# A change to a kernel

A Trainium2 kernel in raw Bass. Each change is traced through the code before it is run; then its result is given, and at the end why.

## The inputs

From the reference program:

~~~python
kernel_name = 'mk_xattn_ffn_d4_seqx_r8_5fcd25'
~~~

The reference program's inputs, by name, type and shape:

~~~text
x: float32 [8, 100, 128]
ctx_1024: float32 [8, 1444, 128]
mask_BxS2_bk0: bool [8, 1444]
mask_BxSxS2_if1: int32 [8, 100, 1444]
L0_xattn_Wq: float32 [128, 128]
L0_xattn_bq: float32 [128]
L0_xattn_Wkv: float32 [256, 128]
L0_xattn_bkv: float32 [256]
L0_xattn_gq: float32 [16, 8]
L0_xattn_gk: float32 [16, 8]
L0_xattn_Wo: float32 [128, 128]
L0_xattn_bo: float32 [128]
L0_ffn_gate_w: float32 [8, 128]
L0_ffn_w13_weight: float32 [8, 512, 128]
L0_ffn_w2_weight: float32 [8, 128, 256]
L1_xattn_Wq: float32 [128, 1024]
L1_xattn_Wk: float32 [128, 1024]
L1_xattn_Wv: float32 [128, 1024]
L1_xattn_Wo: float32 [1024, 128]
L1_ffn_Wq: float32 [128, 2560]
L1_ffn_Wkv: float32 [128, 5120]
L1_ffn_Ws: float32 [128, 40]
L1_ffn_Wd: float32 [128, 40]
L1_ffn_Wo: float32 [64, 640]
L2_xattn_Wq: float32 [128, 128]
L2_xattn_bq: float32 [128]
L2_xattn_Wk: float32 [128, 128]
L2_xattn_bk: float32 [128]
L2_xattn_Wv: float32 [128, 128]
L2_xattn_bv: float32 [128]
L2_xattn_Wo: float32 [128, 128]
L2_xattn_bo: float32 [128]
L2_ffn_gate_w: float32 [16, 128]
L2_ffn_w1: float32 [16, 128, 64]
L2_ffn_w3: float32 [16, 128, 64]
L2_ffn_w2: float32 [16, 64, 128]
L3_xattn_Wq: float32 [128, 128]
L3_xattn_bq: float32 [128]
L3_xattn_Wk: float32 [128, 128]
L3_xattn_bk: float32 [128]
L3_xattn_Wv: float32 [128, 128]
L3_xattn_bv: float32 [128]
L3_xattn_Wo: float32 [128, 128]
L3_xattn_bo: float32 [128]
L3_ffn_w_gate: float32 [128, 8]
L3_ffn_c_fc: float32 [8, 128, 384]
L3_ffn_c_proj: float32 [8, 192, 128]
~~~

## The kernel

This version passes the check below. Parts that the changes do not touch are left out, as marked.

~~~python
from contextlib import ExitStack
import concourse.bass as bass
from concourse import mybir
F32 = mybir.dt.float32
BF16 = mybir.dt.bfloat16
I32 = mybir.dt.int32
U8 = mybir.dt.uint8
ALU = mybir.AluOpType
ACT = mybir.ActivationFunctionType
AX = mybir.AxisListType.X
B = 8
T = 100
D = 128
S = 1444
H = 16
CT = 12
CW = 128
SP_ = CT * CW
NCH = 3
CH = 482
KN = NCH * CH
PAIRS = H // 2
DH = 8
GROUPS = 4
GH = H // GROUPS
GW = GH * T
VW = DH + 1
PARTS = 3
K_SEQ = (0, 1, 2, 0, 1, 0)
STACK = 6 * 16
BIAS_ROW = STACK
ROWS = BIAS_ROW + 3
PAD_ROW = 64
NEG = -float(2 ** 30)
LOWEST = -3.0e38
P_SLOTS = 8
SMALL = (0, 2, 3)
SLOTS = 4 * B
STEPS = GROUPS * CT
LEAD = 4
AHEAD = GH * NCH + LEAD
END = 1 << 30
MOE = {0: (8, 16, 8), 2: (16, 8, 4), 3: (8, 12, 6)}
CAPACITY = 512
SH, SE, SD, SK = 8, 5, 64, 3
SQ = SH * SE * SD
Z_HEADS = 5
def layer(s):
    return s // B
def elem(s):
    return s % B
KEYS_AT = {16: (15, 9, (1, 3, 5)), 17: (15, 40, (1, 7, 9)), 18: (16, 14, (1, 3, 5)), 19: (17, 0, (1, 3, 5))}
def key_lane(t):
    slot, first, _ = KEYS_AT.get(t, (t - 2, 0, None))
    return STEPS * slot + first
def key_steps(t):
    return (1, 2, 4) if t < 2 else KEYS_AT.get(t, (0, 0, (1, 4, 7)))[2]
def key_banks(t):
    return (6, 7, 6) if t < 2 else (6, 6, 6)
def norm_steps(t):
    return (14, 14, 16) if t < 2 else (16, 18, 20)
def side_at(t):
    return STEPS * (t - 1) if t else -2 * STEPS
def value_steps(t):
    return (24, 25, 26, 27) if t in (2 * B, 2 * B + 1) else (13, 16, 18, 20)
def value_banks(t):
    return (6, 7, 6, 7) if t in (2 * B, 2 * B + 1) else (6, 7, 7, 7)
def context_in(t):
    return ("ctxT_in2" if t == 2 * B + 1 else f"ctxT_in{t % 2}"), t
KEYED = [t for t in range(SLOTS) if layer(t) != 1]
def last_values(s):
    return "values", s, GROUPS - 1, CT - 1 if layer(s) == 1 else 2
UPS = {0: ((24, 6), (27, 7), (29, 6), (32, 7), (34, 6), (37, 7), (42, 7), (44, 6)),
       2: ((24, 6), (27, 7), (30, 6), (33, 7)),
       3: ((24, 6), (27, 7), (29, 6), (32, 7), (37, 6), (37, 7))}
DOWNS = {0: ((39, 6), (50, 7)), 2: ((36, 6), (39, 7), (41, 6), (44, 7)), 3: ((43, 6), (43, 7), (46, 6), (46, 7))}
HM = 6
def pieces(l, up, down):
    return sorted([(at + up, "up", i) for i, (at, _) in enumerate(UPS[l])] +
                  [(at + down, "down", k) for k, (at, _) in enumerate(DOWNS[l])])
def down_units(l):
    if l == 0:
        return [(4 * k + 3, [(e, [(2 * e, 0, 128), (2 * e + 1, 0, 128)]) for e in range(4 * k, 4 * k + 4)])
                for k in (0, 1)]
    if l == 2:
        return [(2 * k + 1, [(2 * m + s, [(m, 64 * s, 64)]) for m in range(4 * k, 4 * k + 4)])
                for k in (0, 1) for s in (0, 1)]
    return [(3 * k + 2, [(2 * m + s, [(3 * m + 2 * s, 0, 128), (3 * m + 1, 64 * s, 64)]) for m in (2 * k, 2 * k + 1)])
            for k in (0, 1) for s in (0, 1)]
LIFTED = (0, 1, 2, 3, 7, 17, 18, 19, 20, 21, 31, 40, 41, 42, 43, 44, 45, 46, 47)
def on_vector(s, k):
    return layer(s) == 1 and k not in LIFTED
class Marks:
    def __init__(self, nc, ctx, known):
        self.nc, self.ctx, self.known = nc, ctx, known
        self.sems, self.count, self.mark, self.unit = {}, {}, {}, {}
        self.units = {6: 0, 7: 0}
    def sem(self, name):
        if name not in self.sems:
            self.sems[name] = self.ctx.enter_context(self.nc.semaphore(name))
        return self.sems[name]
    def result(self):
        return dict(self.mark), dict(self.unit)
    def did(self, name, *key, by=1):
        self.count[name] = self.count.get(name, 0) + by
        self.mark[(name,) + key] = self.count[name]
        return self.sem(name), by
    def seen(self, name, *key):
        return self.sem(name), self.known[0][(name,) + key] if self.known else 1
    def so_far(self, name):
        return self.sem(name), self.count[name]
    def take(self, bank, *key):
        n = self.units[bank]
        self.units[bank] = n + 1
        self.unit[key] = (bank, n + 1)
        return n
    def filled(self, *key):
        return self.sem(f"fill{self.unit[key][0]}"), 1
    def full(self, *key):
        bank, n = self.known[1][key] if self.known else (6, 1)
        return self.sem(f"fill{bank}"), n
    def emptied(self, *key):
        bank, n = self.known[1][key] if self.known else (6, 1)
        return self.sem(f"read{bank}"), 1
    def empty(self, *key):
        bank, n = self.known[1][key] if self.known else (6, 1)
        return self.sem(f"read{bank}"), n
    def bank_of(self, *key):
        return self.known[1][key][0] if self.known else 6
def lane(jobs):
    for base, job in jobs:
        for at in job:
            yield base + at
class Weave:
    def __init__(self, *lanes):
        self.lanes = [[-END, g] for g in lanes]
    def run(self, step):
        for one in self.lanes:
            while one[0] <= step:
                one[0] = next(one[1], END)
def build(nc, a, known):
    with ExitStack() as ctx:
        st = Marks(nc, ctx, known)
        did, seen, so_far = st.did, st.seen, st.so_far
        filled, full, emptied, empty = st.filled, st.full, st.emptied, st.empty
        def sb(name, shape, dt=F32):
            return ctx.enter_context(nc.sbuf_tensor(name, shape, dt))
        ident = sb("ident", [128, 128])
        identb = sb("identb", [128, 128], BF16)
# ... lines 150 to 154 left out
        before = sb("before", [128, 128])
        earlier = sb("earlier", [128, 16, 16])
# ... lines 157 to 164 left out
        qt_odd = sb("qt_odd", [128, H * T])
# ... lines 166 to 191 left out
        KS = sb("KS", [128, PAIRS, SP_], BF16)
        qreg = sb("qreg", [128, 2, H * T + 128 - T], BF16)
        QS = [qreg[:, i, 0:H * T].rearrange("p (a n) -> p a n", a=PAIRS) for i in (0, 1)]
# ... lines 195 to 199 left out
        V = [vreg[0:CW, i, :].rearrange("p (c n) -> p c n", n=168) for i in (0, 1)]
        ctxN = [vreg[0:CW, i, 0:CT * D].rearrange("p (c n) -> p c n", n=D) for i in (0, 1)]
        P = sb("P", [128, P_SLOTS, GW])
        accP = sb("accP", [128, 2, GW])
        Osb = sb("Osb", [128, GW])
        oT = sb("oT", [128, 8 * T])
# ... lines 206 to 220 left out
        MZ = sb("MZ", [T, PAIRS, 2, 3], BF16)
# ... lines 222 to 250 left out
        absent = [early[0:T, SP_ + i * SP_ // 2:SP_ + (i + 1) * SP_ // 2].bitcast(BF16) for i in (0, 1)]
        masked = early[0:T, 2 * SP_:2 * SP_ + 2 * CH].rearrange("t (s n) -> t s n", s=2)
        mrow_in = qt_odd[0:B, 0:SP_ // 4]
        mrow = qt_odd[0:B, 512:512 + SP_ // 2].bitcast(BF16)
        bank = [ctx.enter_context(nc.psum_tensor(f"bank{i}", [128, 512], F32)) for i in range(8)]
        as_bf16 = [bank[i][:, :].bitcast(BF16) for i in range(8)]
        heads_ps = bank[5][0:T, 0:H * VW]
        wide_ps, sums_ps = bank[5][:, 0:2 * T], bank[5][:, 2 * T:4 * T]
        shift_small = as_bf16[5][STACK:ROWS, 400:400 + GW]
        def unit_ps(*key):
            return bank[st.bank_of(*key)]
        def unit_bf16(*key):
            return as_bf16[st.bank_of(*key)]
        def of_parity(ap, half, e):
            return ap.rearrange("p (j e q) -> p j e q", j=8, e=2)[:, 4 * half:4 * half + 4, e, :]
        scratch_k = [a["scratch_k"], nc.dram_tensor("scratch_odd", (128, PARTS, SP_), BF16, kind="Internal").ap()]
        def context_of(t):
            return wide_w[:, 0:2, :].rearrange("p a n -> p (a n)")[:, 0:SP_] if t == 2 * B + 1 else ctxT[t % 2][:, :]
# ... lines 269 to 271 left out
            def context(t):
                sp.dma_start(context_of(t), a["ctxT"][elem(t)]).then_inc(*did(*context_in(t), by=16))
            def load(n, l, sem):
                sp.dma_start(w[n, l], a[f"{n}{l}"]).then_inc(*did(sem, by=16))
            def keys_out(t):
                sp.wait_ge(*seen("k_parts", t))
                if t >= 2 and layer(t - 2) != 1:
                    for g in range(GROUPS):
                        sp.wait_ge(*seen(f"ks_in{g}", t - 2))
                sp.dma_start(scratch_k[t % 2][:, :, 0:KN], Kp).then_inc(*did("k_out", t, by=16))
# ... lines 282 to 297 left out
            def contexts():
                for t in range(2, SLOTS):
                    if t == 2 * B + 1:
                        continue
                    if layer(t - 2) == 1:
                        yield STEPS * (t - 1) + 1
                        sp.wait_ge(*seen("scores", t - 2, GROUPS - 1, CT - 1))
                    else:
                        yield STEPS * (t - 3) + max(value_steps(t - 2)) + 2
                        sp.wait_ge(*full("v", t - 2, 3))
                    context(t)
            def odd_context():
                yield STEPS * (2 * B - 2) + 20
                sp.wait_ge(*full("qt", 2 * B - 1, 3))
                context(2 * B + 1)
            def out_at(t):
                return key_lane(t) + (40 if layer(t) == 0 else 21)
            def key_stores():
                for t in KEYED:
                    yield out_at(t)
                    keys_out(t)
            def key_loads():
                for t in KEYED:
                    for g in range(GROUPS):
                        yield max(out_at(t) + 1, STEPS * (t - 1) + CT * (g + 1) if t and layer(t - 1) != 1 else -END)
                        keys_in(t, g)
# ... lines 324 to 345 left out
            def keyed_context():
                for t in range(B, 2 * B):
                    yield STEPS * (t - 1) + 5
                    sp.wait_ge(*seen(*last_values(t - 2)))
                    sp.dma_start(ctxN[t % 2], a["ctxN"][elem(t)]).then_inc(*did(f"ctxN_in{t % 2}", t, by=16))
            def switch_weights():
                for p in range(B, 2 * B):
                    yield STEPS * (p + 1) - 4
                    if p > B:
                        sp.wait_ge(*full("sw", p - 1, 3 * SE - 1))
                    sp.dma_start(swqv, a["swq"]).then_inc(*did("swqv_in", "q", p, by=16))
                    yield STEPS * (p + 1) + 23
                    sp.wait_ge(*full("sw", p, SE - 1))
                    sp.dma_start(swqv, a["swv"]).then_inc(*did("swqv_in", "v", p, by=16))
            def masks():
                for t in range(3 * B, SLOTS):
                    yield STEPS * (t - 2) + 12 if t > 3 * B else STEPS * (t - 1) - 12
                    if t == 3 * B:
                        sp.wait_ge(*full("y1", 2 * B - 1))
                    else:
                        sp.wait_ge(*seen("absent", t - 1))
                    sp.dma_start(mask_in, a["mask"][elem(t)]).then_inc(*did("mask_in", t, by=16))
            def results():
                for p in range(3 * B, SLOTS):
                    yield STEPS * (p + 2) - 2
                    sp.wait_ge(*seen("x_out", p))
                    sp.dma_start(a["out"][elem(p)], x[:, elem(p), :]).then_inc(*did("out_stored", by=16))
# ... lines 373 to 399 left out
            def power(name, s, ap, n):
                pool.tensor_tensor(ap, ap, half_power[0:T, 0:n], ALU.pow).then_inc(*did(name, s))
# ... lines 402 to 416 left out
            def context_bf16(t):
                yield 4
                pool.wait_ge(*seen(*context_in(t)))
                if t == B:
                    pool.wait_ge(*seen("k_out", B - 1))
                elif t >= B + 2:
                    pool.wait_ge(*seen("max_scores", t - 2, STEPS - 1))
                for n in range(4):
                    cols = slice(n * SP_ // 4, (n + 1) * SP_ // 4)
                    pool.tensor_copy(ctxTb[t % 2][:, cols], ctxT[t % 2][:, cols]).then_inc(*did("ctxTb", t, n))
                    yield 5 + n
            def ones_back(t):
                yield 6
                pool.wait_ge(*seen(*last_values(t - 2)))
                pool.memset(V[t % 2][:, :, DH:H * VW:VW], 1.0).then_inc(*did("v_ones", t))
                pool.wait_ge(*so_far("v_ones"))
                pool.wait_ge(*seen("max_scores", t - 2, STEPS - 1))
                pool.memset(qreg[STACK:, t % 2, :], 0.0).then_inc(*did("q_ones", t))
                pool.wait_ge(*so_far("q_ones"))
                pool.memset(qreg[STACK:ROWS, t % 2, :], 1.0).then_inc(*did("q_ones", t))
                pool.wait_ge(*so_far("q_ones"))
            def prepare(t):
                yield 2
                pool.wait_ge(*seen("ln_var_S", t))
                power("ln_rstd_S", t, rstd["S"][:, :], 1)
                if layer(t) == 0:
                    yield 10
                    pool.wait_ge(*seen("q_ms", t))
                    power("q_rms", t, qss[:, :], H)
# ... lines 446 to 477 left out
            def add_up(s, g, c):
                pool.wait_ge(*seen("exp", s, g, c))
                dst = accP[0:CW, g % 2, :]
                src = P[0:CW, (g * CT + c) % P_SLOTS, :]
                if c == 0:
                    if (s, g) > (B, 1):
                        pool.wait_ge(*seen("sums", s - (g < 2), (g - 2) % GROUPS))
                    pool.tensor_copy(dst, src).then_inc(*did("p_added", s, g, c))
                else:
                    pool.wait_ge(*seen("p_added", s, g, c - 1))
                    pool.tensor_tensor(dst, dst, src, ALU.add).then_inc(*did("p_added", s, g, c))
# ... lines 489 to 499 left out
        def _(pe):
            pe.wait_ge(*seen("first_in"))
            pe.wait_ge(*seen("setup"))
            def unit(at, *key):
                n = st.take(at, *key)
                if n:
                    pe.wait_ge(st.sem(f"read{at}"), n)
                return bank[at]
# ... lines 508 to 532 left out
            def values_in(t):
                yield min(value_steps(t))
                pe.wait_ge(*seen(f"weights_in{layer(t)}"))
                pe.wait_ge(*seen(*context_in(t)))
                for u in range(4):
                    yield value_steps(t)[u]
                    ps = unit(value_banks(t)[u], "v", t, u)
                    for c in range(3 * u, 3 * u + 3):
                        mm = pe.matmul(ps[0:CW, (c % 3) * 144:(c % 3) * 144 + 144],
                                       context_of(t)[:, c * CW:(c + 1) * CW], w["wv", layer(t)][:, :], start=True, stop=True)
                    mm.then_inc(*filled("v", t, u))
            def norm_T(n, s, at):
                ps = unit(at, "xnT", n, s)
                pe.wait_ge(*seen(f"xn_{n}", s))
                pe.transpose(ps[:, 0:T], xn[n][:, :], ident[0:T, 0:T]).then_inc(*filled("xnT", n, s))
# ... lines 548 to 667 left out
                def transposed(which, at):
                    src = sq if which == 0 else sk
                    ps = unit(at, "sT", p, which)
                    pe.wait_ge(*seen("expert_sum", p, which, SE - 1))
                    for c in range(4):
                        mm = pe.transpose(ps[:, c * T:(c + 1) * T], src[:, c * 128:(c + 1) * 128], ident[0:T, 0:T])
                    mm.then_inc(*filled("sT", p, which))
# ... lines 675 to 726 left out
                pe.wait_ge(*empty("zT", p))
                for c in range(3):
                    n = 128 if c < 2 else 64
                    mm = pe.matmul(ps[0:T, 0:D], szT[0:n, c * T:(c + 1) * T], swo[0:n, c, :],
                                   start=(c == 0), stop=(c == 2))
                mm.then_inc(*filled("y1", p))
            def max_scores(t, n):
                g, k = divmod(n, GH * NCH)
                i, ch = divmod(k, NCH)
                h = GH * g + i
                l = layer(t)
                if n == 0:
                    if t == 0:
                        pe.wait_ge(*seen("pool_setup"))
                        pe.wait_ge(*seen("const_in"))
                    if l == 1:
                        pe.wait_ge(*seen("qtb", t, 1))
                        pe.wait_ge(*seen("ctxTb", t, 3))
                    else:
                        pe.wait_ge(*empty("qs", t, 0))
                        pe.wait_ge(*empty("qs", t, 1))
                        if t in (2 * B, 2 * B + 1):
                            pe.wait_ge(*seen("q_ones", t))
                if k == 0 and l != 1:
                    pe.wait_ge(*seen(f"ks_in{g}", t))
                if (t, n) >= (0, 2):
                    pe.wait_ge(*seen("max_chunk", t - (n < 2), (n - 2) % STEPS))
                dst = bank[2 + n % 2][:, 0:CH]
                own = slice(h * T, h * T + 128)
                cols = slice(ch * CH, (ch + 1) * CH)
                if l == 1:
                    mm = pe.matmul(dst, qreg[:, t % 2, own], ctxTb[t % 2][:, cols], start=True, stop=True)
                else:
                    mm = pe.matmul(dst, qreg[0:BIAS_ROW + 1, t % 2, own], KS[0:BIAS_ROW + 1, h // 2, cols],
                                   start=True, stop=True)
                mm.then_inc(*did("max_scores", t, n))
            def shift_T(t, g):
                if g == 1:
                    if t and layer(t - 1) != 1:
                        pe.wait_ge(*seen("heads_taken", t - 1))
                    elif t:
                        pe.wait_ge(*seen("oT", t - 1, GROUPS - 1))
                elif layer(t if g else t - 1) == 1 and (t, g) != (B, 0):
                    pe.wait_ge(*(seen("oT", t, g - 2) if g else seen("oT", t - 1, GROUPS - 2)))
                pe.wait_ge(*seen("maxima", t, g))
                if layer(t) == 1:
                    dst = unit(7, "first_shift", t) if (t, g) == (B, 0) else bank[5]
                    for n in range(4):
                        mm = pe.matmul(dst[:, n * T:(n + 1) * T],
                                       MZ[:, 2 * g + n // 2, n % 2, 1 + n % 2:2 + n % 2].to_broadcast([T, 128]),
                                       identb[0:T, 0:T], start=True, stop=True, skip_group_check=True)
                    mm.then_inc(*(filled("first_shift", t) if (t, g) == (B, 0) else did("shift_ps", t, g)))
                    return
                for n in range(4):
                    mm = pe.transpose(shift_small[:, n * T:(n + 1) * T], MZ[:, 2 * g + n // 2, n % 2, :], identb[0:T, 0:T])
                mm.then_inc(*did("shift_ps", t, g))
            def scores(s, g, c):
                l = layer(s)
                t = g * CT + c
                if t == 0 and l == 1:
                    pe.wait_ge(*seen(*context_in(s)))
                    pe.wait_ge(*seen("qtb", s, 1))
                if t == 0 and l == 3:
                    pe.wait_ge(*seen("absent", s))
                    pe.wait_ge(*seen("eyes"))
                lifted = l == 1 and not on_vector(s, t)
                if (s, t) == (B, LIFTED[0]):
                    pe.wait_ge(*seen("lift_in"))
                if c == 0 and l != 1 or lifted and (c == 0 or on_vector(s, t - 1)):
                    pe.wait_ge(*seen("shift", s, g))
                if (s, t) >= (0, 2):
                    last, k = s - (t < 2), (t - 2) % STEPS
                    pe.wait_ge(*seen("shifted" if on_vector(last, k) else "exp", last, k // CT, k % CT))
                ps = bank[t % 2]
                cols = slice(c * CW, (c + 1) * CW)
                if l == 1:
                    mm = pe.matmul(ps[0:CW, 0:GW], ctxT[s % 2][:, cols], qt[s % 2][:, g * GW:(g + 1) * GW], start=True, stop=not lifted)
                    if lifted:
                        mm = pe.matmul(ps[0:CW, 0:GW], lift[:, int(c == CT - 1), :], lifts[:, g % 2, :], start=False, stop=True)
                else:
                    if l == 3:
                        pe.matmul(ps[0:CW, 0:GW], absent[s % 2][:, cols], eyes[0:T, :, :], start=True, stop=False)
                    for n in (0, 1):
                        mm = pe.matmul(ps[0:CW, 2 * T * n:2 * T * (n + 1)], KS[:, 2 * g + n, cols],
                                       QS[s % 2][:, 2 * g + n, :], start=(l != 3), stop=(l != 3 or n == 1))
                mm.then_inc(*did("scores", s, g, c))
            def values(s, g, u):
                pe.wait_ge(*seen("exp", s, g, 4 * u + 3))
                if u == 0:
                    if g:
                        pe.wait_ge(*seen("o_copied", s, g - 1))
                    elif s:
                        pe.wait_ge(*seen("o_copied", s - 1, GROUPS - 1))
                    if g == 0:
                        pe.wait_ge(*empty("v", s, 2))
                        pe.wait_ge(*empty("v", s, 3))
                        if s in (2 * B, 2 * B + 1):
                            pe.wait_ge(*seen("v_ones", s))
                for lo, hi, v0 in ((0, 3 * T, 0), (3 * T, GW, 3 * VW)):
                    for r in range(4):
                        c = 4 * u + r
                        v = GH * VW * g + v0
                        mm = pe.matmul(bank[4][32 * r:32 * r + 32, lo:hi], V[s % 2][:, c, v:v + 32],
                                       P[0:CW, (g * CT + c) % P_SLOTS, lo:hi],
                                       start=(u == 0 and lo == 0), stop=(u == 2), skip_group_check=True)
                mm.then_inc(*did("values", s, g, u))
            def heads_out(s, g):
                pe.wait_ge(*seen("o_copied", s, g))
                for i in range(GH):
                    h = GH * g + i
                    mm = pe.matmul(bank[5][0:T, h * VW:(h + 1) * VW], Osb[:, i * T:(i + 1) * T],
                                   picks[:, i, :], start=True, stop=True, skip_group_check=True)
                mm.then_inc(*did("heads", s, g))
            def wide_values(s, g, c):
                pe.wait_ge(*seen("exp", s, g, c))
                if c == 0:
                    if g:
                        pe.wait_ge(*seen("o_copied", s, g - 1))
                    else:
                        pe.wait_ge(*seen("o_copied", s - 1, GROUPS - 1))
                        pe.wait_ge(*seen(f"ctxN_in{s % 2}", s))
                mm = pe.matmul(bank[4][:, 0:GW], ctxN[s % 2][:, c, :], P[0:CW, (g * CT + c) % P_SLOTS, :],
                               start=(c == 0), stop=(c == CT - 1))
                mm.then_inc(*did("values", s, g, c))
            def wide_sums(s, g):
                pe.wait_ge(*seen("p_added", s, g, CT - 1))
                if (s, g) != (2 * B - 1, GROUPS - 1):
                    pe.wait_ge(*(seen("shift", s, g + 1) if g < GROUPS - 1 else seen("shift", s + 1, 0)))
                for i in range(GH):
                    r = 64 * (i % 2)
                    mm = pe.matmul(sums_ps[r:r + 64, (i // 2) * T:(i // 2 + 1) * T], ones[0:CW, 0:64],
                                   accP[0:CW, g % 2, i * T:(i + 1) * T], start=True, stop=True, skip_group_check=True)
                mm.then_inc(*did("sums", s, g))
            def wide_heads(s, g):
                pe.wait_ge(*seen("o_copied", s, g))
                for i in range(GH):
                    h = GH * g + i
                    r = 64 * (i % 2)
                    mm = pe.matmul(wide_ps[r:r + 64, (i // 2) * T:(i // 2 + 1) * T], w["wv", 1][:, h * 64:(h + 1) * 64],
                                   Osb[:, i * T:(i + 1) * T], start=True, stop=True, skip_group_check=True)
                mm.then_inc(*did("heads", s, g))
            ps = unit(6, "expand")
            for ch in range(NCH):
# ... lines 870 to 878 left out
            for j in range(-2 * STEPS, (SLOTS + 2) * STEPS):
                s, k = divmod(j, STEPS)
                g, c = divmod(k, CT)
                if 0 <= s < SLOTS:
                    scores(s, g, c)
                ps_, pg = divmod(s * GROUPS + g - 1, GROUPS)
                ns, ng = divmod(s * GROUPS + g + 1, GROUPS)
                if c == 10 and 0 <= ns < SLOTS:
                    shift_T(ns, ng)
                if 0 <= s < SLOTS and layer(s) != 1 and c in (6, 10):
                    values(s, g, c // 4 - 1)
                if 0 <= ps_ < SLOTS and layer(ps_) != 1:
                    if c == 2:
                        values(ps_, pg, 2)
                    if c == 7:
                        heads_out(ps_, pg)
                if 0 <= s < SLOTS and layer(s) == 1 and c >= 5:
                    for n in {5: (0, 1), 6: (2, 3)}.get(c, (c - 3,)):
                        wide_values(s, g, n)
                if 0 <= ps_ < SLOTS and layer(ps_) == 1:
                    if c < 3:
# ... lines 900 to 908 left out
        def _(act):
            act.preload_act_table_set("natural_log_exp_and_others")
            act.wait_ge(*seen("setup"))
            def keys(t):
# ... lines 913 to 915 left out
                for ch in range(NCH):
# ... lines 917 to 919 left out
                    if ch == 0:
                        if t == 2 * B:
                            act.wait_ge(*seen("scores", t - 2, GROUPS - 1, CT - 1))
                            act.wait_ge(*seen("max_scores", t - 2, STEPS - 1))
                        elif t:
# ... lines 925 to 937 left out
                if l == 0:
# ... lines 939 to 947 left out
                    for ch in range(NCH):
                        cols = slice(ch * CH, (ch + 1) * CH)
                        yield 23 + 2 * ch
                        if ch == 0:
                            act.wait_ge(*seen("k_normed", t, NCH - 1))
                        act.activation(Kp[:, 0, cols], Kf[:, cols], ACT.Copy).then_inc(*did("k_high", t, ch))
                for ch in range(NCH):
                    cols = slice(ch * CH, (ch + 1) * CH)
                    yield (30 if l == 0 else 13) + 2 * ch
                    act.wait_ge(*seen("k_rest", t, ch))
                    act.activation(Kp[:, 1, cols], Kf[:, cols], ACT.Copy).then_inc(*did("k_middle", t, ch))
            def values_in(t):
                for u in range(4):
                    yield value_steps(t)[u] + 1
                    act.wait_ge(*full("v", t, u))
                    if u == 0 and t >= 2:
                        act.wait_ge(*seen(*last_values(t - 2)))
                    act.activation(V[t % 2][:, 3 * u:3 * u + 3, 0:H * VW].rearrange("p a (h d) -> p a h d", d=VW)[:, :, :, 0:DH],
                                   unit_ps("v", t, u)[0:CW, 0:432].rearrange("p (a h d) -> p a h d", a=3, d=VW)[:, :, :, 0:DH],
                                   ACT.Copy).then_inc(*emptied("v", t, u))
            def prepare(t):
                l = layer(t)
                if l != 1:
# ... lines 971 to 975 left out
                    act.wait_ge(*seen("q_middle", t))
                    act.activation(Qz[:, :, 4, :], Qz[:, :, 3, :], ACT.Copy).then_inc(*did("q_copied", t))
                    yield 23
                    act.wait_ge(*full("qs", t, 0))
                    if t >= 2:
                        act.wait_ge(*seen("max_scores", t - 2, STEPS - 1))
                        act.wait_ge(*seen("scores", t - 2, GROUPS - 1, CT - 1))
                    act.activation(QS[t % 2][0:STACK, 0:4, :].rearrange("p a n -> p (a n)"),
                                   unit_bf16("qs", t, 0)[0:STACK, 0:8 * T], ACT.Copy).then_inc(*emptied("qs", t, 0))
                    return
                yield 10
# ... lines 987 to 989 left out
                else:
                    act.wait_ge(*full("qt", t - 1, 3))
                act.activation(qTh[:, 0:400], unit_ps("qh", t, 0)[:, 0:400], ACT.Copy, scale=0.125).then_inc(*emptied("qh", t, 0))
                for half in (0, 1):
                    yield 16 + 4 * half
                    act.wait_ge(*full("qt", t, 2 * half))
                    if t == B:
                        act.wait_ge(*seen("k_parts", t - 1))
                        act.wait_ge(*seen("scores", t - 2, GROUPS - 1, CT - 1))
                        act.wait_ge(*seen("max_scores", t - 2, STEPS - 1))
                    else:
                        act.wait_ge(*seen("max_scores", t - 2, STEPS - 1))
                        act.wait_ge(*seen("scores", t - 2, GROUPS - 1, CT - 1))
                    act.activation(of_parity(qt[t % 2], half, 0), unit_ps("qt", t, 2 * half)[:, 0:400].rearrange("p (j q) -> p j q", j=4),
                                   ACT.Copy).then_inc(*emptied("qt", t, 2 * half))
                    yield 18 + 4 * half
                    act.wait_ge(*empty("qt", t, 2 * half))
                    act.wait_ge(*empty("qt", t, 2 * half + 1))
                    cols = slice(800 * half, 800 * half + 800)
                    act.activation(qtb[t % 2][:, cols], qt[t % 2][:, cols], ACT.Copy).then_inc(*did("qtb", t, half))
            def ffn(p):
                l = layer(p)
                if l == 1:
                    yield from switch(p)
                    return
                yield 12
                act.wait_ge(*full("attnT", p))
                act.activation(attnT[:, :], unit_ps("attnT", p)[:, 0:T], ACT.Copy).then_inc(*emptied("attnT", p))
                yield 28
                act.wait_ge(*seen("top", p))
                act.activation(ex[:, 0:MOE[l][0]], lg[:, 0:MOE[l][0]], ACT.Exp, bias=small[:, 0:1]).then_inc(*did("route_exp", p))
            def experts(p):
                l = layer(p)
                for at, what, i in pieces(l, 1, 1):
                    if what == "up":
                        yield at
                        act.wait_ge(*full("up", p, i))
                        if i >= HM:
                            act.wait_ge(*full("down", p, 0))
                        elif p and layer(p - 1) != 1:
                            act.wait_ge(*full("down", p - 1, len(DOWNS[layer(p - 1)]) - 1))
                        act.activation(hm[:, i % HM, :], unit_ps("up", p, i)[:, 0:2 * T], ACT.Tanh, scale=0.5
                                       ).then_inc(*did("tanh", p, i))
# ... lines 1033 to 1048 left out
            def switch_out(p):
                yield 59
                act.wait_ge(*full("zT", p))
                act.activation(szT[:, 0:2 * T], unit_ps("zT", p)[:, 0:2 * T], ACT.Copy).then_inc(*did("zT_wide", p))
                act.activation(szT[0:64, 2 * T:3 * T], unit_ps("zT", p)[0:64, 2 * T:3 * T], ACT.Copy).then_inc(*did("zT_rest", p))
                act.wait_ge(*seen("zT_wide", p))
                act.wait_ge(*seen("zT_rest", p))
                act.sem_inc(*emptied("zT", p))
            def exps(s, g, c):
# ... lines 1058 to 1064 left out
                if t >= 0:
                    os, k = divmod(t, STEPS)
                    og, oc = divmod(k, CT)
                    if layer(os) == 1:
                        act.wait_ge(*seen("values", os, og, oc))
                        act.wait_ge(*seen("p_added", os, og, oc))
                    else:
                        act.wait_ge(*seen("values", os, og, oc // 4))
                act.activation(P[0:CW, n, :], bank[c % 2][0:CW, 0:GW], ACT.Exp).then_inc(*did("exp", s, g, c))
            def shift(t, g):
                if (t, g) == (B, 0):
                    act.wait_ge(*full("first_shift", t))
                    act.activation(shifts[:, g % 2, :], unit_ps("first_shift", t)[:, 0:GW], ACT.Copy).then_inc(*emptied("first_shift", t))
                    act.activation(lifts[STACK:STACK + 1, g % 2, :], unit_ps("first_shift", t)[STACK:STACK + 1, 0:GW], ACT.Copy
                                   ).then_inc(*did("shift", t, g))
                    act.wait_ge(*empty("first_shift", t))
                    act.sem_inc(*did("shift", t, g))
                    return
                act.wait_ge(*seen("shift_ps", t, g))
                if layer(t) == 1:
                    act.activation(shifts[:, g % 2, :], bank[5][:, 0:GW], ACT.Copy).then_inc(*did("shift", t, g))
                    act.activation(lifts[STACK:STACK + 1, g % 2, :], bank[5][STACK:STACK + 1, 0:GW], ACT.Copy
                                   ).then_inc(*did("shift", t, g))
                    return
                act.activation(QS[t % 2][STACK:ROWS, 2 * g:2 * g + 2, :].rearrange("p a n -> p (a n)"), shift_small, ACT.Copy
                               ).then_inc(*did("shift", t, g))
            def group_out(s, g):
                if layer(s) == 1:
                    act.wait_ge(*seen("values", s, g, CT - 1))
                else:
                    act.wait_ge(*seen("values", s, g, 2))
                if (s, g) != (0, 0):
                    act.wait_ge(*(seen("heads", s, g - 1) if g else seen("heads", s - 1, GROUPS - 1)))
                act.activation(Osb[:, :], bank[4][:, 0:GW], ACT.Copy).then_inc(*did("o_copied", s, g))
            act.wait_ge(*full("expand"))
            act.activation(expand[:, :], unit_ps("expand")[0:96, 0:128], ACT.Copy, scale=0.5).then_inc(*emptied("expand"))
            side = Weave(lane((STEPS * (p + 1), ffn(p)) for p in range(SLOTS)),
                         lane((STEPS * (p + 1), experts(p)) for p in range(SLOTS) if layer(p) != 1),
# ... lines 1103 to 1106 left out
            for j in range(-2 * STEPS, (SLOTS + 2) * STEPS):
                s, k = divmod(j, STEPS)
                g, c = divmod(k, CT)
                if 0 <= s < SLOTS:
                    exps(s, g, c)
                ps_, pg = divmod(s * GROUPS + g - 1, GROUPS)
                if 0 <= ps_ < SLOTS and c == (3 if layer(ps_) == 1 else 4):
                    group_out(ps_, pg)
                ns, ng = divmod(s * GROUPS + g + 1, GROUPS)
                if c == 10 and 0 <= ns < SLOTS:
                    shift(ns, ng)
                side.run(j)
        @block.vector
        def _(dve):
            V_ = nc.vector
            V_.memset(eps6[:, :], 1e-6).then_inc(*did("setup"))
            dve.wait_ge(*seen("first_in"))
            V_.tensor_copy(identb[:, :], ident[:, :]).then_inc(*did("setup"))
            dve.wait_ge(*seen("const_in"))
            V_.tensor_tensor(gqk[:, 0, :], gqk[:, 0, :], gqk[:, 1, :], ALU.mult).then_inc(*did("constants"))
# ... lines 1127 to 1131 left out
            def link(ins, order):
                ins.then_inc(*did(order))
                return so_far(order)
# ... lines 1135 to 1148 left out
            def prepare(t):
                l = layer(t)
                X = x[:, elem(t), :]
# ... lines 1152 to 1155 left out
                V_.tensor_copy(xnT["S"][:, :], unit_ps("xnT", "S", t)[:, 0:T]).then_inc(*emptied("xnT", "S", t))
# ... lines 1157 to 1239 left out
            def keys(t):
                for ch in range(NCH):
                    cols = slice(ch * CH, (ch + 1) * CH)
                    yield norm_steps(t)[ch] + 1
                    dve.wait_ge(*full("k_rms", t, ch))
                    dve.wait_ge(*seen("k_biased", t, ch))
                    V_.tensor_tensor(Kf[:, cols], Kf[:, cols], unit_ps("k_rms", t, ch)[:, 0:CH], ALU.mult
                                     ).then_inc(*emptied("k_rms", t, ch))
                    dve.wait_ge(*empty("k_rms", t, ch))
                    dve.sem_inc(*did("k_normed", t, ch))
# ... lines 1250 to 1274 left out
            def ffn(p):
                l = layer(p)
                X = x[:, elem(p), :]
                F = "order_F"
# ... lines 1279 to 1286 left out
                        dve.wait_ge(*full("sw", p - 1, 3 * SE - 1))
                    V_.tensor_copy(xnT["F"][:, :], unit_ps("xnT", "F", p)[:, 0:T]).then_inc(*emptied("xnT", "F", p))
                    yield from switch(p)
                    return
                e = MOE[l][0]
                yield 8
                dve.wait_ge(*seen("heads", p, GROUPS - 1))
                o3 = heads_ps.rearrange("t (h d) -> t h d", h=H)
                m = link(V_.reciprocal(rsum[:, :], o3[:, :, DH:VW].rearrange("t h d -> t (h d)")), F)
                dve.wait_ge(*m)
                V_.tensor_tensor(attn[:, :].rearrange("t (h d) -> t h d", h=H), o3[:, :, 0:DH],
                                 rsum[:, :].unsqueeze(2).to_broadcast([T, H, DH]), ALU.mult).then_inc(*did("heads_taken", p))
                yield 8.5
                dve.wait_ge(*seen("heads_taken", p))
                V_.tensor_tensor(attn[:, :].rearrange("t (h d) -> t h d", h=H), attn[:, :].rearrange("t (h d) -> t h d", h=H),
                                 w["bv", l][0:T, :].rearrange("t (h d) -> t h d", h=H)[:, :, 0:DH], ALU.add).then_inc(*did("attn", p))
# ... lines 1303 to 1319 left out
                dve.wait_ge(*empty("logits", p))
                V_.tensor_reduce(small[:, 0:1], lg[:, 0:e], AX, ALU.max, negate=True).then_inc(*did("top", p))
                yield 29
                dve.wait_ge(*seen("route_exp", p))
# ... lines 1324 to 1366 left out
            def experts(p):
                l = layer(p)
                X = x[:, elem(p), :]
# ... lines 1370 to 1398 left out
            def switch(p):
                F = "order_F"
                X = x[:, elem(p), :]
# ... lines 1402 to 1475 left out
            def switch_out(p):
                X = x[:, elem(p), :]
                yield 57
                dve.wait_ge(*seen("z_sums", p))
                dve.wait_ge(*seen("z_part", p, SH - 1))
                V_.tensor_tensor(sz, sz, sz_part, ALU.add).then_inc(*did("switch_z", p))
                yield 61
                dve.wait_ge(*full("y1", p))
                V_.tensor_tensor(X, X, unit_ps("y1", p)[0:T, 0:D], ALU.add).then_inc(*emptied("y1", p))
                dve.wait_ge(*empty("y1", p))
                dve.sem_inc(*did("x_out", p))
            def maxima(t, n):
                g, k = divmod(n, GH * NCH)
                i, ch = divmod(k, NCH)
                l = layer(t)
                dve.wait_ge(*seen("max_scores", t, n))
                src = bank[2 + n % 2][0:T, 0:CH]
                if l == 3:
                    if n == 0:
                        dve.wait_ge(*seen("absent", t))
                    if (t, n) >= (3 * B, 2):
                        dve.wait_ge(*seen("max_chunk", t - (n < 2), (n - 2) % STEPS))
                    V_.tensor_tensor_reduce(masked[:, n % 2, :], src, absent[t % 2][:, ch * CH:(ch + 1) * CH],
                                            1.0, LOWEST, ALU.add, ALU.max, mxp[:, GH * g + i, ch:ch + 1]
                                            ).then_inc(*did("max_chunk", t, n))
                else:
                    V_.reduce_max(mxp[:, GH * g + i, ch:ch + 1], src, AX).then_inc(*did("max_chunk", t, n))
                if k == GH * NCH - 1:
                    dve.wait_ge(*seen("max_chunk", t, n))
                    V_.tensor_reduce(MZ[:, :, :, :].rearrange("t p e k -> t p (e k)")[:, 2 * g:2 * g + 2, 1:6:4],
                                     mxp[:, 4 * g:4 * g + 4, :].rearrange("t (p e) c -> t p e c", e=2), AX, ALU.max, negate=True
                                     ).then_inc(*did("maxima", t, g))
            def subtract(s, g, c):
                dve.wait_ge(*seen("scores", s, g, c))
                if c == 0 or not on_vector(s, g * CT + c - 1):
                    dve.wait_ge(*seen("shift", s, g))
                os, k = divmod(STEPS * s + g * CT + c - P_SLOTS, STEPS)
                og, oc = divmod(k, CT)
                if layer(os) == 1:
                    dve.wait_ge(*seen("values", os, og, oc))
                    dve.wait_ge(*seen("p_added", os, og, oc))
                else:
                    dve.wait_ge(*seen("values", os, og, oc // 4))
                dst = P[0:CW, (g * CT + c) % P_SLOTS, :]
                src = bank[c % 2][0:CW, 0:GW]
# ... lines 1521 to 1523 left out
                else:
                    V_.tensor_tensor(dst, src, shifts[:, g % 2, :], ALU.add).then_inc(*did("shifted", s, g, c))
            def wide_out(s, g):
                dve.wait_ge(*seen("sums", s, g))
                if g == 0 and s > B:
                    dve.wait_ge(*full("y", s - 1))
                m = link(V_.reciprocal(over_sums[:, :], sums_ps), "order_M")
                dve.wait_ge(*seen("heads", s, g))
                dve.wait_ge(*m)
                V_.tensor_tensor(oT[:, 2 * g * T:(2 * g + 2) * T], wide_ps, over_sums[:, :], ALU.mult).then_inc(*did("oT", s, g))
            side = Weave(lane((STEPS * (p + 1), ffn(p)) for p in range(SLOTS)),
                         lane((STEPS * (p + 1), experts(p)) for p in range(SLOTS) if layer(p) != 1),
# ... lines 1536 to 1584 left out
    def values(v):
        v = v.reshape(v.shape[0], H, DH)
        return r(np.concatenate([v, np.zeros((v.shape[0], H, 1), f)], 2).reshape(v.shape[0], H * VW))
    def value_bias(v):
        v = v.reshape(1, H, DH)
        v = np.concatenate([v, np.ones((1, H, 1), f)], 2).reshape(H * VW)
        return wide(v)
# ... lines 1592 to 1605 left out
    def in_rows(v):
        return r(v.reshape(-1, 128, v.shape[1]).transpose(1, 0, 2))
# ... lines 1608 to 1632 left out
def kernel(**inputs):
# ... lines 1634 to 1640 left out
    for _ in range(2):
        nc = bacc.Bacc("TRN2", target_bir_lowering=False, num_devices=1)
        a = {n: nc.dram_tensor(f"in_{n}", v.shape, mybir.dt.from_np(v.dtype), kind="ExternalInput").ap()
             for n, v in arrays.items()}
        a["scratch_k"] = nc.dram_tensor("scratch_k", (128, PARTS, SP_), BF16, kind="Internal").ap()
        a["out"] = nc.dram_tensor("out_x", (B, T, D), F32, kind="ExternalOutput").ap()
# ... lines 1647 to 1650 left out
~~~

## The check

Each version is built for the chip and then run in the instruction-level simulator with its race detector on. The run must end, and the outputs must be finite and agree with the reference within bounds. A version can fail by a data race, a semaphore race, a deadlock, NaN or inf, wrong values, a read of memory that it has not written, or a refusal by the build. The simulator fills memory that was never written with NaN and refuses most reads of bytes that still belong to an earlier tile.

## Change 1, to the kernel above

~~~diff
--- before.py
+++ after.py
@@ -68,6 +68,29 @@
 def context_in(t):
     return ("ctxT_in2" if t == 2 * B + 1 else f"ctxT_in{t % 2}"), t
 KEYED = [t for t in range(SLOTS) if layer(t) != 1]
+def tenants():
+    place, turn, last = {}, 0, {}
+    for t in range(SLOTS):
+        two = layer(t) == 1 or t == 2 * B
+        turn = 0 if two else turn
+        for n in range(STEPS):
+            if n % CT == 2:
+                s, g = (t, n // CT - 1) if n >= CT else (t - 1, GROUPS - 1)
+                if s >= 0 and layer(s) != 1:
+                    b = 5 if two else (2, 3, 5)[turn % 3]
+                    place["shift", s, g] = b, last.get(b)
+                    last[b] = "shift", s, g
+                    turn += 1
+            b = 2 + n % 2 if two else (2, 3, 5)[turn % 3]
+            place["max", t, n] = b, last.get(b)
+            last[b] = "max", t, n
+            turn += 1
+        if t == 2 * B - 1:
+            last[5] = "heads", t, GROUPS - 1
+    b = (2, 3, 5)[turn % 3]
+    place["shift", SLOTS - 1, GROUPS - 1] = b, last[b]
+    return place
+TENANTS = tenants()
 def last_values(s):
     return "values", s, GROUPS - 1, CT - 1 if layer(s) == 1 else 2
 UPS = {0: ((24, 6), (27, 7), (29, 6), (32, 7), (34, 6), (37, 7), (42, 7), (44, 6)),
@@ -254,9 +277,9 @@
         mrow = qt_odd[0:B, 512:512 + SP_ // 2].bitcast(BF16)
         bank = [ctx.enter_context(nc.psum_tensor(f"bank{i}", [128, 512], F32)) for i in range(8)]
         as_bf16 = [bank[i][:, :].bitcast(BF16) for i in range(8)]
-        heads_ps = bank[5][0:T, 0:H * VW]
         wide_ps, sums_ps = bank[5][:, 0:2 * T], bank[5][:, 2 * T:4 * T]
-        shift_small = as_bf16[5][STACK:ROWS, 400:400 + GW]
+        heads_ps = bank[4][0:T, GW:GW + GH * VW]
+        heads_in = qt_odd[0:T, 1280:1280 + H * VW]
         def unit_ps(*key):
             return bank[st.bank_of(*key)]
         def unit_bf16(*key):
@@ -730,6 +753,8 @@
                     mm = pe.matmul(ps[0:T, 0:D], szT[0:n, c * T:(c + 1) * T], swo[0:n, c, :],
                                    start=(c == 0), stop=(c == 2))
                 mm.then_inc(*filled("y1", p))
+            def read(held):
+                return seen({"max": "max_chunk", "shift": "shift", "heads": "oT"}[held[0]], *held[1:])
             def max_scores(t, n):
                 g, k = divmod(n, GH * NCH)
                 i, ch = divmod(k, NCH)
@@ -749,9 +774,10 @@
                             pe.wait_ge(*seen("q_ones", t))
                 if k == 0 and l != 1:
                     pe.wait_ge(*seen(f"ks_in{g}", t))
-                if (t, n) >= (0, 2):
-                    pe.wait_ge(*seen("max_chunk", t - (n < 2), (n - 2) % STEPS))
-                dst = bank[2 + n % 2][:, 0:CH]
+                at, held = TENANTS["max", t, n]
+                if held:
+                    pe.wait_ge(*read(held))
+                dst = bank[at][:, 0:CH]
                 own = slice(h * T, h * T + 128)
                 cols = slice(ch * CH, (ch + 1) * CH)
                 if l == 1:
@@ -761,13 +787,12 @@
                                    start=True, stop=True)
                 mm.then_inc(*did("max_scores", t, n))
             def shift_T(t, g):
-                if g == 1:
-                    if t and layer(t - 1) != 1:
-                        pe.wait_ge(*seen("heads_taken", t - 1))
-                    elif t:
-                        pe.wait_ge(*seen("oT", t - 1, GROUPS - 1))
-                elif layer(t if g else t - 1) == 1 and (t, g) != (B, 0):
-                    pe.wait_ge(*(seen("oT", t, g - 2) if g else seen("oT", t - 1, GROUPS - 2)))
+                if (t, g) == (B, 1):
+                    pe.wait_ge(*seen("shift", B - 1, GROUPS - 1))
+                elif layer(t) == 1 and (t, g) != (B, 0):
+                    pe.wait_ge(*(seen("oT", t, g - 2) if g >= 2 else seen("oT", t - 1, GROUPS - 2 + g)))
+                elif (t, g) == (2 * B, 0):
+                    pe.wait_ge(*seen("oT", t - 1, GROUPS - 2))
                 pe.wait_ge(*seen("maxima", t, g))
                 if layer(t) == 1:
                     dst = unit(7, "first_shift", t) if (t, g) == (B, 0) else bank[5]
@@ -777,8 +802,11 @@
                                        identb[0:T, 0:T], start=True, stop=True, skip_group_check=True)
                     mm.then_inc(*(filled("first_shift", t) if (t, g) == (B, 0) else did("shift_ps", t, g)))
                     return
+                at, held = TENANTS["shift", t, g]
+                if held:
+                    pe.wait_ge(*read(held))
                 for n in range(4):
-                    mm = pe.transpose(shift_small[:, n * T:(n + 1) * T], MZ[:, 2 * g + n // 2, n % 2, :], identb[0:T, 0:T])
+                    mm = pe.transpose(as_bf16[at][STACK:ROWS, n * T:(n + 1) * T], MZ[:, 2 * g + n // 2, n % 2, :], identb[0:T, 0:T])
                 mm.then_inc(*did("shift_ps", t, g))
             def scores(s, g, c):
                 l = layer(s)
@@ -812,6 +840,11 @@
                 mm.then_inc(*did("scores", s, g, c))
             def values(s, g, u):
                 pe.wait_ge(*seen("exp", s, g, 4 * u + 3))
+                if u == 1:
+                    if g:
+                        pe.wait_ge(*seen("heads_in", s, g - 1))
+                    elif s and layer(s - 1) != 1:
+                        pe.wait_ge(*seen("heads_in", s - 1, GROUPS - 1))
                 if u == 0:
                     if g:
                         pe.wait_ge(*seen("o_copied", s, g - 1))
@@ -833,8 +866,7 @@
             def heads_out(s, g):
                 pe.wait_ge(*seen("o_copied", s, g))
                 for i in range(GH):
-                    h = GH * g + i
-                    mm = pe.matmul(bank[5][0:T, h * VW:(h + 1) * VW], Osb[:, i * T:(i + 1) * T],
+                    mm = pe.matmul(heads_ps[:, i * VW:(i + 1) * VW], Osb[:, i * T:(i + 1) * T],
                                    picks[:, i, :], start=True, stop=True, skip_group_check=True)
                 mm.then_inc(*did("heads", s, g))
             def wide_values(s, g, c):
@@ -993,6 +1025,8 @@
                 for half in (0, 1):
                     yield 16 + 4 * half
                     act.wait_ge(*full("qt", t, 2 * half))
+                    if t == B + 1:
+                        act.wait_ge(*seen("heads_taken", B - 1))
                     if t == B:
                         act.wait_ge(*seen("k_parts", t - 1))
                         act.wait_ge(*seen("scores", t - 2, GROUPS - 1, CT - 1))
@@ -1086,8 +1120,13 @@
                     act.activation(lifts[STACK:STACK + 1, g % 2, :], bank[5][STACK:STACK + 1, 0:GW], ACT.Copy
                                    ).then_inc(*did("shift", t, g))
                     return
-                act.activation(QS[t % 2][STACK:ROWS, 2 * g:2 * g + 2, :].rearrange("p a n -> p (a n)"), shift_small, ACT.Copy
-                               ).then_inc(*did("shift", t, g))
+                act.activation(QS[t % 2][STACK:ROWS, 2 * g:2 * g + 2, :].rearrange("p a n -> p (a n)"),
+                               as_bf16[TENANTS["shift", t, g][0]][STACK:ROWS, 0:GW], ACT.Copy).then_inc(*did("shift", t, g))
+            def heads_out(s, g):
+                act.wait_ge(*seen("heads", s, g))
+                if g == 0 and s and layer(s - 1) != 1:
+                    act.wait_ge(*seen("heads_taken", s - 1))
+                act.activation(heads_in[:, 36 * g:36 * g + 36], heads_ps, ACT.Copy).then_inc(*did("heads_in", s, g))
             def group_out(s, g):
                 if layer(s) == 1:
                     act.wait_ge(*seen("values", s, g, CT - 1))
@@ -1112,6 +1151,8 @@
                 ps_, pg = divmod(s * GROUPS + g - 1, GROUPS)
                 if 0 <= ps_ < SLOTS and c == (3 if layer(ps_) == 1 else 4):
                     group_out(ps_, pg)
+                if c == 7 and 0 <= ps_ < SLOTS and layer(ps_) != 1:
+                    heads_out(ps_, pg)
                 ns, ng = divmod(s * GROUPS + g + 1, GROUPS)
                 if c == 10 and 0 <= ns < SLOTS:
                     shift(ns, ng)
@@ -1290,8 +1331,8 @@
                     return
                 e = MOE[l][0]
                 yield 8
-                dve.wait_ge(*seen("heads", p, GROUPS - 1))
-                o3 = heads_ps.rearrange("t (h d) -> t h d", h=H)
+                dve.wait_ge(*seen("heads_in", p, GROUPS - 1))
+                o3 = heads_in.rearrange("t (h d) -> t h d", h=H)
                 m = link(V_.reciprocal(rsum[:, :], o3[:, :, DH:VW].rearrange("t h d -> t (h d)")), F)
                 dve.wait_ge(*m)
                 V_.tensor_tensor(attn[:, :].rearrange("t (h d) -> t h d", h=H), o3[:, :, 0:DH],
@@ -1489,7 +1530,7 @@
                 i, ch = divmod(k, NCH)
                 l = layer(t)
                 dve.wait_ge(*seen("max_scores", t, n))
-                src = bank[2 + n % 2][0:T, 0:CH]
+                src = bank[TENANTS["max", t, n][0]][0:T, 0:CH]
                 if l == 3:
                     if n == 0:
                         dve.wait_ge(*seen("absent", t))
~~~

### Trace

1. The hunks in order.
 - `tenants()` maps each max-score chunk and each small shift to a bank in {2, 3, 5} plus the previous holder.
 - `heads_ps` moves from bank 5 to bank 4 columns 400:436. `heads_in` is a new view of `qt_odd` columns 1280:1424. `shift_small` goes.
 - `read(held)` maps a holder to `max_chunk`, `shift` or `oT`.
 - `max_scores` and `maxima` take their bank from the table.
 - `shift_T` gets new waits, and its transposes write `as_bf16[at]`.
 - `values` waits `heads_in` at u == 1. `heads_out` on PE writes bank 4.
 - ACT `prepare` waits `heads_taken` at t == B+1. ACT `shift` reads the table's bank. ACT gains `heads_out`.
 - DVE `ffn` reads `heads_in`.

2. Is `heads_in` free memory? It is 144 fp32 columns, 1280 to 1424 of the 1600 in `qt_odd`. `mrow` ends at 512 + 768 = 1280, so it does not overlap. The tensor is also `qt[1]` in layer 1. Slot 9 is its first writer there, and ACT waits `heads_taken` of slot 7. In slot 16, ACT `heads_out` waits `heads(16,0)`, which PE issues after every `scores(15, ...)`. Each group writes 36 columns, and DVE waits for group 3. ACT does not overwrite group 0 before `heads_taken` of the previous slot. The printed lines close this.

3. The table, first trips. At t = 0, turn 0: n = 0 takes bank 2, n = 1 bank 3, n = 2 bank 5 (s = -1, so no shift), n = 3 bank 2 held by max(0,0). At n = 14, shift(0,0) takes one place before max(0,14). PE issues `shift_T` at c == 10. Group 0 of a slot gets its shift at the step whose max index, with AHEAD = 4*3 + 4 = 16, is also n = 14 of that slot. The call that issues `max_scores` lies in omitted lines, but this distance agrees with the table's `n % CT == 2`. For such chunks the holder is an earlier max or shift, read by DVE or ACT without needing later PE work.

4. Table, middle trip, t = 8 (layer 1, two = True). At n = 2 it places shift(7,3) in bank 5. Later layer-1 slots skip shifts, since `layer(s) != 1` fails. `shift_T(8,1)` waits `seen("shift", B - 1, GROUPS - 1)` before taking bank 5, and g ≥ 2 waits `oT` of g - 2. At (9,0), the wait is `oT(8,2)`, and at (9,1) it is `oT(8,3)`. The `oT` waits keep two groups of distance and match the removed waits.

5. Table at the return from layer 1. After the inner loop of t = 15, the code runs `last[5] = "heads", t, GROUPS - 1`, that is ("heads", 15, 3). At t = 16, two is True. n = 2 gives (s,g) = (15,3), which is layer 1 and skipped. The max chunks use banks 2 and 3 only. n = 14 gives (16,0), layer 2, b = 5, so `place["shift", 16, 0] = 5, ("heads", 15, 3)`.

6. When does PE reach that wait? `shift_T(ns, ng)` runs at c == 10 with `divmod(s * GROUPS + g + 1, GROUPS)`. (16,0) comes from s = 15, g = 3, so j = 15*48 + 36 + 10 = 766. There PE first waits `oT(15,2)` by the new `elif (t, g) == (2 * B, 0)`, then `maxima(16,0)`. After that `at, held = TENANTS["shift", t, g]` and `pe.wait_ge(*read(held))` wait for `seen("oT", 15, 3)`.

7. Who raises `oT(15,3)`? DVE `wide_out(15,3)`, after `seen("sums", 15, 3)` and `seen("heads", 15, 3)`. Both are PE increments. `wide_heads(15,3)` waits `o_copied(15,3)`, and ACT's `group_out` gives that after `values(15,3,11)`. PE issues `wide_values(s, g, n)` at c ≥ 5, from c = 7 on with n = c - 3, so c = 11 reaches n = 8 only. Chunks 9 to 11 fall in the `ps_` branch at c < 3, at j ≥ 768. Even `scores(15,3,11)` is at j = 767, after the wait at 766. Could the count be met otherwise? `oT` is raised once per (s,g) in DVE order, and (15,3) is the last, with value 32. When PE stands at 766 at most 31 can have arrived. PE waits for work that its own later instructions must feed.

8. Does an unprinted line break the circle? Lines 900 to 908 are left out, but `sums(15,3)` needs `p_added(15,3,11)`, hence `exp(15,3,11)` and `scores(15,3,11)`, whose call is printed at j = 767. So the circle holds on visible lines. The replaced code waited at g == 0 only for `oT(t-1, GROUPS - 2)`, and left `oT(t-1, 3)` to g == 1.

9. Bank 4, remaining places. `values(s,g,0)` at c = 6 opens the sum with `start=(u == 0 and lo == 0)`. `heads_out(ps_,pg)` at c = 7 now writes bank 4, partitions 0:100, with `start=True`, and `values(s,g,1)` at c = 10 comes with start False. The Trainium skill's PSUM page states that a first matmul clears the written bits of the whole 2 KiB bank over the quadrants it touches, here all four. So u = 1 overwrites the sum of chunks 0 to 3 rather than adding. The new u == 1 wait orders accesses, but the bits stay cleared. The lost sum gives wrong values in every such group, if the run reaches its end.

10. Slot 8 opens another place: `heads_out(7,3)` at c = 7 precedes `wide_values(8,0,4)` on PE, which waits only `exp(8,0,4)`. Meanwhile ACT reads `heads_ps` in bank 4. The columns differ (400:436 against 0:400), but the bank and quadrants are the same, and nothing orders that read with the PE writes. The PSUM page calls this a collision. Whether the detector works per bank or per byte is not shown.

11. Legality of the moved operands: the transposes write bf16 at partitions 96:99 from column 0 and ACT reads the same range. `heads_ps` ends at column 436 of 512. The ACT copy goes from PSUM to SBUF in fp32. Nothing here is refused.

12. Weighing. The cycle of steps 5 to 7 is certain on every schedule: PE stops at `shift_T(16,0)`, and a values comparison is never reached. The cleared bits of step 9 are certain too, but show only in outputs at the end. The unordered bank 4 access of step 10 is met earlier in the run, yet counts only if the detector reports disjoint bytes of one bank. The forecast is a deadlock, with a bank conflict second and wrong values third.

Verdict before the run: it deadlocks (chance of passing: 2 in 100).

### Result

The version failed with a data race.

~~~text
PsumBankConflict: PSUM bank conflict (core 0): Activation READ(bank4) and the earlier PE WRITE(bank4) both use PSUM bank 4, partitions 0-31, and nothing orders them: the earlier instruction is PE instruction #2929 and engine Activation is only synchronized with PE instructions through #2925.
Prior Instruction I-7779 :  PE Matmult wait:S[exp]>=390 out=[dt.float32@bank4_set:[[512, 128], [1, 400]]] in=[dt.float32@P_set+2000:[[3200, 128], [1, 400]], dt.float32@vreg_set+640:[[4032, 128], [1, 128]]] start_tensor_calc=False stop_tensor_calc=False tile_size=(128, 128) tile_position=(0, 0)  update:S[values]++1
Current Instruction I-22842 : ACT Activation wait:S[heads]>=32 out=[dt.float32@qt_odd_set+1388:[[1600, 100], [1, 36]]] in=[dt.float32@bank4_set+400:[[512, 100], [1, 36]], 0, 1, 0] func=ActivationFunctionType.Copy  update:S[heads_in]++1
~~~

## Trying a fix

Step 10 found it: heads>=32 is ACT heads_out(7,3), and exp>=390 is wide_values(8,0,5), PE #2929, in bank 4. The read must precede wide_values(8,0,0). Steps 9 and 5 to 7 hold too: start flags and the holder of shift(16,0) are mended.

~~~diff
--- before.py
+++ after.py
@@ -80,5 +80,5 @@
                     b = 5 if two else (2, 3, 5)[turn % 3]
                     place["shift", s, g] = b, last.get(b)
-                    last[b] = "shift", s, g
+                    last[b] = ("heads", 2 * B - 1, GROUPS - 1) if (s, g) == (2 * B, 0) else ("shift", s, g)
                     turn += 1
             b = 2 + n % 2 if two else (2, 3, 5)[turn % 3]
@@ -87,5 +87,5 @@
             turn += 1
         if t == 2 * B - 1:
-            last[5] = "heads", t, GROUPS - 1
+            last[5] = "heads", t, GROUPS - 2
     b = (2, 3, 5)[turn % 3]
     place["shift", SLOTS - 1, GROUPS - 1] = b, last[b]
@@ -868,5 +868,6 @@
                 for i in range(GH):
                     mm = pe.matmul(heads_ps[:, i * VW:(i + 1) * VW], Osb[:, i * T:(i + 1) * T],
-                                   picks[:, i, :], start=True, stop=True, skip_group_check=True)
+                                   picks[:, i, :], start=(s, g) in ((B - 1, GROUPS - 1), (SLOTS - 1, GROUPS - 1)),
+                                   stop=True, skip_group_check=True)
                 mm.then_inc(*did("heads", s, g))
             def wide_values(s, g, c):
@@ -878,4 +879,6 @@
                         pe.wait_ge(*seen("o_copied", s - 1, GROUPS - 1))
                         pe.wait_ge(*seen(f"ctxN_in{s % 2}", s))
+                        if s == B:
+                            pe.wait_ge(*seen("heads_in", B - 1, GROUPS - 1))
                 mm = pe.matmul(bank[4][:, 0:GW], ctxN[s % 2][:, c, :], P[0:CW, (g * CT + c) % P_SLOTS, :],
                                start=(c == 0), stop=(c == CT - 1))
@@ -923,5 +926,5 @@
                     if c == 2:
                         values(ps_, pg, 2)
-                    if c == 7:
+                    if c == (5 if (ps_, pg) == (B - 1, GROUPS - 1) else 7):
                         heads_out(ps_, pg)
                 if 0 <= s < SLOTS and layer(s) == 1 and c >= 5:
@@ -1147,4 +1150,6 @@
                 s, k = divmod(j, STEPS)
                 g, c = divmod(k, CT)
+                if (s, g, c) == (B, 0, 5):
+                    heads_out(B - 1, GROUPS - 1)
                 if 0 <= s < SLOTS:
                     exps(s, g, c)
@@ -1152,5 +1157,5 @@
                 if 0 <= ps_ < SLOTS and c == (3 if layer(ps_) == 1 else 4):
                     group_out(ps_, pg)
-                if c == 7 and 0 <= ps_ < SLOTS and layer(ps_) != 1:
+                if c == 7 and 0 <= ps_ < SLOTS and layer(ps_) != 1 and (ps_, pg) != (B - 1, GROUPS - 1):
                     heads_out(ps_, pg)
                 ns, ng = divmod(s * GROUPS + g + 1, GROUPS)
~~~

PE writes heads(7,3) and ACT copies them before the wide sum opens; ACT needs only PE work through step 5, so no circle forms. Elsewhere the heads overwrite cleared columns 400:436 and leave the sums' bits alone. shift(16,0) waits oT(15,2), and shift(16,1) waits oT(15,3), both reachable. The main risk is a hazard in left-out lines that the removed waits used to cover, such as another use of qt_odd or bank 5. Chance of passing: 72 in 100.

The patched version passed the check.

The run confirms that the patched version ends race-free with right values; it was not run on a chip. The patch cures the fault with a real order: `wide_values(8,0,0)` waits for ACT's copy. "The read must precede wide_values(8,0,0)" is too strong: with the heads write left at c = 7 and its start flag False, a wait before chunk 4, the first after that write, also orders the read. No run tested the start-flag and holder hunks alone.

## Why change 1 failed

The case turns on the bank rule: the Trainium skill's PSUM page has two engines in one bank and quadrant collide, disjoint columns included, and the check applies it too. A chip would likely be harmed (not run). The u == 1 wait covers only `values`, which layer 1 does not call. Before the change the heads lay in bank 5, guarded by `heads_taken`.

The trace in hindsight. Step 12 went wrong. It set step 10's race below the deadlock: "yet counts only if the detector reports disjoint bytes of one bank". The PSUM page gives the chip's rule by bank and quadrant, and the message shows that the detector goes by bank too. The missing order is certain, and slot 8 precedes the wait at the end of slot 15.

Step 2 claims too much with "The printed lines close this". The printed ACT copy writes only one parity of `qt[1]`, and the lines that write the other parity are left out, as other uses of `qt_odd` may be; the pass of the patched version supports the placement, but the printed lines alone do not prove it.

The deadlock of steps 5 to 8 follows from the printed lines (not run alone). The patched version ran to its end with `shift(16,0)` held by `oT(15,2)` and `shift(16,1)` by `oT(15,3)`.

Step 9's cleared bits stand for the small groups (not run alone), but it missed that `heads_out(7,3)` also clears the bits of wide chunks 0 to 3 of slot 8. The patched version issues that one before the wide sum opens. It gives the other heads matmuls start False, except those of `heads_out(31,3)`, after which no sum follows in bank 4.

To carry over. When a small result moves into spare columns of an accumulator's PSUM bank, check every writer of that bank, the next layer's different code path included, for a wait on the other engine's read, and check whose written bits its start flag clears. Then rank the faults by where each is first met.
